# A change to a kernel

A Trainium2 kernel in raw Bass. Each change is traced through the code before it is run; then its result is given, and at the end why.

## The inputs

From the reference program:

~~~python
kernel_name = 'mk_adaln_d1_jaxref_r8_e43f67'
~~~

The reference program's inputs, by name, type and shape:

~~~text
L0_attn_x: float32 [2, 1024, 128]
L0_attn_W_q: float32 [128, 128]
L0_attn_b_q: float32 [128]
L0_attn_W_k: float32 [128, 128]
L0_attn_b_k: float32 [128]
L0_attn_W_v: float32 [128, 128]
L0_attn_b_v: float32 [128]
L0_attn_W_o: float32 [128, 128]
L0_attn_b_o: float32 [128]
L0_ffn_gate_w: float32 [16, 128]
L0_ffn_Wg: float32 [16, 256, 128]
L0_ffn_Wu: float32 [16, 256, 128]
L0_ffn_Wd: float32 [16, 128, 256]
L0_ffn_Ws_g: float32 [256, 128]
L0_ffn_Ws_u: float32 [256, 128]
L0_ffn_Ws_d: float32 [128, 256]
L0_c: float32 [2, 128]
L0_wmod: float32 [128, 768]
~~~

## The kernel

This version passes the check below. Parts that the changes do not touch are left out, as marked.

~~~python
from contextlib import ExitStack
import concourse.bass as bass
from concourse import mybir
P = 128
B, N, D = 2, 1024, 128
H = 16
E, F = 16, 256
CAP = 2 * N // E
FT = F // P
TILES = B * N // P
TPB = N // P
GT = 4
GROUPS = TILES // GT
GPB = GROUPS // B
GN = GT * P
HALF = N // 2
QUARTERS = HALF // P
ROUNDS = CAP // 8
ROWS = 2 * B * E
UNITS = 2 * B
WCOLS = 3 * FT * P
PAIRS = E // 2
WSLOTS = 4
XSLOTS = 2 * UNITS
AHEAD = 6
LN_EPS = 1e-5
F32 = mybir.dt.float32
F32R = mybir.dt.float32r
U32 = mybir.dt.uint32
ALU = mybir.AluOpType
ACT = mybir.ActivationFunctionType
AX_X = mybir.AxisListType.X
EARLY = {"c": (0, B), "bq": (B, B + 1), "eps": (B + 1, B + 2), "wmod": (B + 2, B + 2 + 6 * D)}
ATTN = {"wq": (0, 128), "wk": (128, 256), "wv": (256, 384), "wo": (384, 512), "bv": (512, 640),
        "bo": (640, 768), "gate": (768, 784)}
CONST = {"ident": (0, 128), "flip": (128, 256), "blocks": (256, 384), "heads": (384, 400),
         "dec": (400, 408), "epsdec": (408, 416)}
MOD_SA, MOD_CA, MOD_GA, MOD_SB, MOD_CB, MOD_GB = range(6)
def adaln_moe_block(nc, x, early, attn, bk_row, const, iota, wexp, out):
    xhat_rows = [nc.dram_tensor(f"xhat_rows{b}", [N, D], F32, kind="Internal").ap() for b in range(B)]
    base_rows = [nc.dram_tensor(f"base_rows{b}", [N, D], F32, kind="Internal").ap() for b in range(B)]
# ... lines 42 to 44 left out
    with ctx:
        def sb(name, shape, dt=F32):
            return ctx.enter_context(nc.sbuf_tensor(name, shape, dt))
        def sem(name):
            return ctx.enter_context(nc.semaphore(name))
# ... lines 50 to 75 left out
        gb_diag = sb("gb_diag", [P, B, P])
        gb_row = sb("gb_row", [P, B, D])
        wo_gated = sb("wo_gated", [P, B, D])
        bo_gated = sb("bo_gated", [P, B, D])
# ... lines 80 to 104 left out
        where = sb("where", [ROWS, CAP], U32)
        wheref = sb("wheref", [ROWS, CAP])
        lists = sb("lists", [P, 2, 2, B * E])
        first_wins = sb("first_wins", [P, B * E])
        second_place = sb("second_place", [P, B * E])
        place_gap = sb("place_gap", [P, B * E])
        place_add = sb("place_add", [P, B * E])
        chosen_w = sb("chosen_w", [P, E, B])
        chosen_at = sb("chosen_at", [P, E, B])
        chosen_row = sb("chosen_row", [P, E, B], U32)
        gelu_s = sb("gelu_s", [P, 2, FT, GN])
        up_s = sb("up_s", [P, 2, FT, GN])
        hid_s = sb("hid_s", [P, 2, FT, GN])
        xe = sb("xe", [P, XSLOTS, D])
        xeT = sb("xeT", [P, UNITS, P])
        gelu_e = sb("gelu_e", [P, UNITS, FT, P])
        hid_e = sb("hid_e", [P, UNITS, FT, P])
        weighed = sb("weighed", [P, B, D])
        back = sb("back", [P, B, N], F32R)
        eo_full = sb("eo_full", [P, B, D])
        eo_hi = sb("eo_hi", [P, B, D], F32R)
        eo_lo = sb("eo_lo", [P, B, D], F32R)
        base_sb = sb("base_sb", [P, TILES, D])
        moeT = sb("moeT", [P, GROUPS, GN])
        y_sb = sb("y_sb", [P, TILES, D])
        def col(t, table, name):
            a, b = table[name]
            return t[:, a:b]
        def group(t, g):
            return t[:, g * GT:(g + 1) * GT, :]
        def tiled(p, width=P):
            return p.rearrange("p (t q) -> p t q", q=width)
        ident, flip = col(const_sb, CONST, "ident"), col(const_sb, CONST, "flip")
        blocks, heads = col(const_sb, CONST, "blocks"), col(const_sb, CONST, "heads")
        dec, epsdec = col(const_sb, CONST, "dec"), col(const_sb, CONST, "epsdec")
        eps_col = col(early_sb, EARLY, "eps")
        wmod_at = EARLY["wmod"][0]
        def modulation(j, b):
            return mod[:, j * B + b:j * B + b + 1]
        def gate_col(which, b):
            return gates[:, which, b:b + 1]
        psum = ctx.enter_context(nc.psum_tensor("psum", [P, 8 * GN], F32))
        def banks(i, n=1):
            return psum[:, i * GN:(i + n) * GN]
        q_ps, k_ps, v_ps = banks(0), banks(1), banks(2)
        kv_ps = (banks(3), banks(0))
# ... lines 151 to 157 left out
        def norm_ps(n):
            return t_ps[n % 2] if n < GROUPS else route_ps[n - GROUPS]
        acc = (banks(0), banks(3), banks(5), banks(4))
        room = (banks(1), banks(2), banks(6), banks(7))
        hid_ps = room
        merge_ps = room[3]
        gu_ps, xeT_ps, eo_ps = room[0:2], room[2], room[3]
        x_in = [sem(f"x_in{g}") for g in range(GROUPS)]
        early_in, attn_in, const_in, bk_in = sem("early_in"), sem("attn_in"), sem("const_in"), sem("bk_in")
# ... lines 167 to 170 left out
        rows_in = [sem(f"rows_in{n}") for n in range(XSLOTS)]
        scattered = [sem(f"scattered{b}") for b in range(B)]
        base_in = [sem(f"base_in{b}") for b in range(B)]
        y_out = sem("y_out")
# ... lines 175 to 190 left out
        logit_mm = sem("logit_mm")
        top_done, shift_done, expd_done = sem("top_done"), sem("shift_done"), sem("expd_done")
        total_done, rtotal_done, score_done = sem("total_done"), sem("rtotal_done"), sem("score_done")
        scoresT_mm = sem("scoresT_mm")
        max_done, place_done, strike_done, wheref_done = (sem("max_done"), sem("place_done"), sem("strike_done"),
                                                          sem("wheref_done"))
        lists_mm, merge_steps, flip_mm = sem("lists_mm"), sem("merge_steps"), sem("flip_mm")
        sg_mm, su_mm = sem("sg_mm"), sem("su_mm")
        sgelu_done, sup_done, shid_done, sdown_mm = sem("sgelu_done"), sem("sup_done"), sem("shid_done"), sem("sdown_mm")
        xeT_mm, xeT_done, gu_mm = sem("xeT_mm"), sem("xeT_done"), sem("gu_mm")
        gelu_done, hid_done, eo_mm = sem("gelu_done"), sem("hid_done"), sem("eo_mm")
        weighed_done, lo_done = sem("weighed_done"), sem("lo_done")
        hi_done, back_done, back_mm = sem("hi_done"), sem("back_done"), sem("back_mm")
        moe_act, moe_dve, moeT_mm, y_done = sem("moe_act"), sem("moe_dve"), sem("moeT_mm"), sem("y_done")
        MOD_COPIED, MOD_SCALES = 1, 3
        LISTED, MERGED = 1, 8
        BE = B * E
        def second(u):
            return u // B == 1
        def number(p):
            k, odd = p
            return k * 2 + odd
        def before(p):
            k, odd = p
            return (k, 0) if odd else (k - 1, 1)
        def after(p):
            k, odd = p
            return (k + 1, 0) if odd else (k, 1)
        def x_slot(p, u):
            return p[1] * UNITS + u
        def w_slot(p, u):
            return p[1] * 2 + u // B
        FIRST, LAST = (0, 0), (PAIRS // 2 - 1, 1)
        def same(p, q):
            return isinstance(p[0], int) and p == q
        def all_steps(engine, step):
            for u in range(UNITS):
                step(FIRST, u)
            step(after(FIRST), 0)
            with engine.Fori(0, PAIRS // 2 - 1) as k:
                for u in range(1, UNITS):
                    step((k, 1), u)
                for u in range(UNITS):
                    step((k + 1, 0), u)
                step((k + 1, 1), 0)
            for u in range(1, UNITS):
                step(LAST, u)
        block = ctx.enter_context(nc.Block())
        @block.sync
        def _(sp):
            sp.dma_start(group(x_sb, 0), group(x_v, 0)).then_inc(x_in[0], 16)
            sp.dma_start(early_sb[:, :], early).then_inc(early_in, 16)
            sp.dma_start(group(x_sb, 1), group(x_v, 1)).then_inc(x_in[1], 16)
            sp.dma_start(const_sb[:, :], const).then_inc(const_in, 16)
            sp.dma_start(attn_sb[:, :], attn).then_inc(attn_in, 16)
            sp.dma_start(bk_sb[:, :], bk_row).then_inc(bk_in, 16)
            for g in range(2, GROUPS):
                sp.dma_start(group(x_sb, g), group(x_v, g)).then_inc(x_in[g], 16)
            sp.dma_start(wshared[:, :], wexp[E, :, :]).then_inc(shared_in, 16)
            sp.dma_start(iota_sb[:, :], iota).then_inc(iota_in, 16)
            for n in range(WSLOTS):
                sp.dma_start(wring[:, n, :], wexp[n, :, :]).then_inc(w_in[n], 16)
            for g in range(GROUPS):
                rows = slice((g % GPB) * GN, (g % GPB + 1) * GN)
                sp.wait_ge(x1_done, g + 1)
                sp.dma_start(base_rows[g // GPB][rows, :].rearrange("(t p) d -> p t d", p=P), group(xg, g)).then_inc(base_out, 16)
                sp.wait_ge(xhat_dve, (GROUPS + g + 1) * GT // 2)
                sp.wait_ge(xhat_pool, (GROUPS + g + 1) * GT // 2)
                sp.dma_start(xhat_rows[g // GPB][rows, :].rearrange("(t p) d -> p t d", p=P), group(xhat, g)).then_inc(rows_out, 16)
            with sp.Fori(1, PAIRS // 2) as k:
                for n in range(WSLOTS):
                    sp.wait_ge(eo_mm, (k - 1) * 2 * UNITS + B * (n + 1))
                    sp.dma_start(wring[:, n, :], wexp[bass.ds(k * WSLOTS + n, 1), :, :].rearrange("a p n -> p (a n)")).then_inc(w_in[n], 16)
            for b in range(B):
                sp.wait_ge(scattered[b], 16 * (PAIRS))
                sp.dma_start(base_sb[:, b * TPB:(b + 1) * TPB, :], base_rows[b].rearrange("(t p) d -> p t d", p=P))\
                    .then_inc(base_in[b], 16)
            for g in range(GROUPS):
                sp.wait_ge(y_done, g + 1)
                sp.dma_start(group(out_v, g), group(y_sb, g)).then_inc(y_out, 16)
            sp.wait_ge(y_out, 16 * GROUPS)
        @block.gpsimd
        def _(pool):
            def normalise(n, src):
                g = n % GROUPS
                pool.wait_ge(rstd_done, 2 * n + 2)
                if n >= GROUPS:
                    pool.wait_ge(xT_mm, g + 1)
                for t in range(GT // 2):
                    m = n * GT + t
                    pool.tensor_scalar(xhat[:, g * GT + t, :], src[:, g * GT + t, :], minus_mean[:, m:m + 1], rstd[:, m:m + 1],
                                       op0=ALU.add, op1=ALU.mult).then_inc(xhat_pool, 1)
            for n in range(GROUPS):
                normalise(n, x_sb)
            pool.wait_ge(gated_done, 2)
            for g in range(GROUPS):
                pool.tensor_tensor(group(xg, g), group(x_sb, g),
                                   bo_gated[:, g // GPB:g // GPB + 1, :].to_broadcast([P, GT, D]),
                                   op=ALU.add).then_inc(xg_done, 1)
            pool.wait_ge(gate_steps, 4)
            for b in range(B):
                pool.tensor_scalar(gb_diag[:, b, :], ident, gate_col(1, b), 0.0, op0=ALU.mult, op1=ALU.add).then_inc(gbdiag_done, 1)
            for n in range(GROUPS, 2 * GROUPS):
                normalise(n, xg)
            for c in range(GROUPS):
                for f in range(FT):
                    n = c * FT + f + 1
                    pool.wait_ge(sgelu_done, n)
                    pool.wait_ge(sup_done, n)
                    if c >= 2:
                        pool.wait_ge(sdown_mm, c - 1)
                    pool.tensor_tensor(hid_s[:, c % 2, f, :], gelu_s[:, c % 2, f, :], up_s[:, c % 2, f, :],
                                       op=ALU.mult).then_inc(shid_done, 1)
            def expert_batch(n):
                return n // B, n % B
            def gather(n):
                e, b = expert_batch(n)
                if n >= XSLOTS:
                    pool.wait_ge(xeT_mm, n - XSLOTS + 1)
                pool.indirect_dma_start(
                    out=xe[:, n % XSLOTS, :], out_offset=None, in_=xhat_rows[b],
                    in_offset=bass.IndirectOffsetOnAxis(ap=chosen_row[:, e, b:b + 1], axis=0)).then_inc(rows_in[n % XSLOTS], 16)
            def scatter(n):
                e, b = expert_batch(n)
                if n >= UNITS:
                    pool.wait_ge(scattered[b], 16 * (n // UNITS))
                pool.wait_ge(weighed_done, n // UNITS * B + b + 1)
                pool.indirect_dma_start(
                    out=base_rows[b], out_offset=bass.IndirectOffsetOnAxis(ap=chosen_row[:, e, b:b + 1], axis=0),
                    in_=weighed[:, b, :], in_offset=None, compute_op=ALU.add).then_inc(scattered[b], 16)
            pool.wait_ge(rows_out, 16 * GROUPS)
            pool.wait_ge(base_out, 16 * GROUPS)
            pool.wait_ge(merge_steps, MERGED)
            for n in range(-AHEAD, B * E):
                if n + AHEAD < B * E:
                    gather(n + AHEAD)
                if n >= 1 and not second((n - 1) % UNITS):
                    scatter(n - 1)
        @block.scalar
        def _(act):
            act.wait_ge(early_in, 16)
            act.activation(exp_c[:, :], col(early_sb, EARLY, "c"), ACT.Exp, scale=-1.0).then_inc(exp_c_done, 1)
            def norm_std(n):
                act.wait_ge(moments_done, (n + 1) * GT)
                act.activation(std[:, n * GT:(n + 1) * GT], moments[:, n * GT:(n + 1) * GT, 1], ACT.Sqrt,
                               bias=eps_col).then_inc(std_done, 1)
            def modulated(n, scale, shift):
                g = n % GROUPS
                act.wait_ge(xT_mm, n + 1)
                act.activation(group(hT, g), tiled(norm_ps(n)), ACT.Identity, scale=scale[:, g // GPB:g // GPB + 1],
                               bias=modulation(shift, g // GPB)).then_inc(hT_done, 1)
            def modulated_a(g):
                if g == 0:
                    act.wait_ge(mod_steps, MOD_SCALES)
                modulated(g, scale_a, MOD_SA)
            def query(g):
                act.wait_ge(q_mm, g + 1)
                act.activation(group(qT, g), tiled(q_ps), ACT.Relu, bias=col(early_sb, EARLY, "bq")).then_inc(q_done, 1)
            def key(g):
                act.wait_ge(k_mm, g + 1)
                if g >= 2:
                    act.wait_ge(kv_mm, g - 1)
                act.activation(k_sb[:, g % 2, :, :], tiled(k_ps), ACT.Relu).then_inc(k_done, 1)
# ... lines 354 to 364 left out
            def attention_out(g):
                act.wait_ge(attT_mm, g + 1)
                if g >= 2:
                    act.wait_ge(y_mm, g - 1)
                act.activation(attT[:, g % 2, :, :], tiled(attT_ps), ACT.Copy).then_inc(attT_done, 1)
            def modulated_b(g):
                modulated(GROUPS + g, scale_b, MOD_SB)
# ... lines 372 to 383 left out
            for b in range(B):
                act.wait_ge(shift_done, (b + 1) * GPB)
                at = slice(b * TPB, (b + 1) * TPB)
                act.activation(expd[:, at, :], shifted[:, at, :], ACT.Exp).then_inc(expd_done, 1)
            act.wait_ge(gb_mm, 1)
            act.activation(gb_row[:, :, :], tiled(gb_ps[:, 0:B * D]), ACT.Copy).then_inc(gbrow_done, 1)
            for c in range(GROUPS):
                for f in range(FT):
                    n = c * FT + f + 1
                    act.wait_ge(sg_mm, n)
                    if c >= 2:
                        act.wait_ge(shid_done, n - 2 * FT)
                    act.activation(gelu_s[:, c % 2, f, :], hid_ps[f], ACT.Gelu).then_inc(sgelu_done, 1)
                    act.wait_ge(su_mm, n)
                    act.activation(up_s[:, c % 2, f, :], hid_ps[FT + f], ACT.Copy).then_inc(sup_done, 1)
            def evacuate_x(p, u):
                b = u % B
                act.wait_ge(xeT_mm, number(p) * UNITS + u + 1)
                act.activation(xeT[:, u, :], xeT_ps[:, u * P:(u + 1) * P], ACT.Identity,
                               scale=scale_b[:, b:b + 1], bias=modulation(MOD_SB, b)).then_inc(xeT_done, 1)
            def gelu(p, u):
                act.wait_ge(gu_mm, number(p) * UNITS + u + 1)
                act.activation(gelu_e[:, u, :, :], tiled(gu_ps[u % 2][:, 0:F]), ACT.Gelu).then_inc(gelu_done, 1)
            def high_part(p, u):
                b = u % B
                act.wait_ge(eo_mm, number(p) * UNITS + u + 1)
                if not same(p, FIRST):
                    act.wait_ge(back_mm, number(before(p)) * B + b + 1)
                act.activation(eo_hi[:, b, :], eo_ps[:, 0:D], ACT.Copy,
                               scale=chosen_w[:, bass.ds(number(p) * 2 + 1, 1), b]).then_inc(hi_done, 1)
                act.activation(eo_full[:, b, :], eo_ps[:, 0:D], ACT.Copy,
                               scale=chosen_w[:, bass.ds(number(p) * 2 + 1, 1), b]).then_inc(hi_done, 1)
            def step(p, u):
                if u + 1 < UNITS:
                    evacuate_x(p, u + 1)
                elif not same(p, LAST):
                    evacuate_x(after(p), 0)
                gelu(p, u)
                if u == 3:
                    high_part(p, 2)
                elif u == 0 and not same(p, FIRST):
                    high_part(before(p), 3)
            def gate_moe(g):
                act.wait_ge(back_mm, B * (PAIRS - 1) + g // GPB + 1)
                act.activation(moeT[:, g, :], acc[g], ACT.Copy, scale=gate_col(1, g // GPB)).then_inc(moe_act, 1)
            act.wait_ge(merge_steps, MERGED)
            evacuate_x(FIRST, 0)
            all_steps(act, step)
            high_part(LAST, UNITS - 1)
            for g in range(GROUPS - 1):
                gate_moe(g)
        @block.vector
        def _(dve):
            dve.memset(ones[:, :], 1.0).then_inc(ones_set, 1)
            dve.wait_ge(ones_set, 1)
            dve.tensor_copy(ones_two[:, :], ones[0:2, 0:P]).then_inc(ones_set, 1)
            def norm_stats(n, src):
                g = n % GROUPS
                for t in range(GT):
                    dve.bn_stats(stats[:, n * GT + t, :], src[:, g * GT + t, :]).then_inc(stats_done, 1)
                for t in range(GT):
                    dve.wait_ge(stats_done, n * GT + t + 1)
                    dve.bn_aggr(moments[:, n * GT + t, :], stats[:, n * GT + t, :]).then_inc(moments_done, 1)
            def normalise(n, src):
# ... lines 448 to 456 left out
                for t in range(GT // 2, GT):
                    m = n * GT + t
                    dve.tensor_scalar(xhat[:, g * GT + t, :], src[:, g * GT + t, :], minus_mean[:, m:m + 1], rstd[:, m:m + 1],
                                      op0=ALU.add, op1=ALU.mult).then_inc(xhat_dve, 1)
            dve.wait_ge(x_in[0], 16)
            norm_stats(0, x_sb)
# ... lines 463 to 482 left out
            dve.scalar_tensor_tensor(bk_parts[:, :], bk_sb[:, 0:D], bk_sb[:, D + 1:D + 2], bk_rest[:, :],
                                     op0=ALU.mult, op1=ALU.add).then_inc(bk_steps, 1)
            dve.wait_ge(x_in[2], 16)
            norm_stats(2, x_sb)
# ... lines 487 to 492 left out
            dve.wait_ge(gate_steps, 3)
            dve.scalar_tensor_tensor(gates[:, :, :], gate_sign[:, :, :], -1.0, gate_size[:, :, :], op0=ALU.add, op1=ALU.mult)\
                .then_inc(gate_steps, 1)
            dve.wait_ge(gate_steps, 4)
# ... lines 497 to 509 left out
            def heads_of(b):
                dve.wait_ge(kv_mm, (b + 1) * GPB)
                dve.tensor_copy(ksum[:, b:b + 1], kv_ps[b][:, D:D + 1]).then_inc(ksum_done, 1)
                dve.wait_ge(ksum_done, b + 1)
                dve.scalar_tensor_tensor(kv_full[:, b, :], col(attn_sb, ATTN, "bv"), ksum[:, b:b + 1],
                                         kv_ps[b][:, 0:D], op0=ALU.mult, op1=ALU.add).then_inc(kvfull_done, 1)
                dve.tensor_scalar_mul(kv_heads[:, b, D:D + H], heads, ksum[:, b:b + 1]).then_inc(kv_done, 1)
                dve.wait_ge(kvfull_done, b + 1)
                dve.tensor_tensor(kv_heads[:, b, 0:D], kv_full[:, b, :], blocks, op=ALU.mult).then_inc(kv_done, 1)
            for g in range(GROUPS):
                if g >= 2:
                    dve.wait_ge(kv_mm, g - 1)
                dec_g = dec[:, (g % GPB) * GT:(g % GPB + 1) * GT].unsqueeze(2)
                dve.tensor_copy(v_sb[:, g % 2, :, D:D + 1], dec_g).then_inc(v_done, 1)
                dve.wait_ge(v_mm, g + 1)
                dve.tensor_tensor(v_sb[:, g % 2, :, 0:D], tiled(v_ps), dec_g.to_broadcast([P, GT, D]),
                                  op=ALU.mult).then_inc(v_done, 1)
                if g == GPB:
                    heads_of(0)
            def divide(g):
                s = g % 2
                dve.wait_ge(o_mm, g + 1)
                if g >= 2:
                    dve.wait_ge(attT_mm, g - 1)
                eps_g = epsdec[:, (g % GPB) * GT:(g % GPB + 1) * GT]
                o = tiled(o_ps[s], 256)
                dve.tensor_tensor(den[:, s, :, :], o[:, :, D:D + H], eps_g.unsqueeze(2).to_broadcast([P, GT, H]),
                                  op=ALU.add).then_inc(den_done, 1)
                dve.wait_ge(den_done, g + 1)
                dve.reciprocal(rden[:, s, :, :], den[:, s, :, :]).then_inc(rden_done, 1)
# ... lines 540 to 544 left out
            def residual(g):
                dve.wait_ge(y_mm, g + 1)
                dve.wait_ge(xg_done, g + 1)
                dve.tensor_tensor(group(xg, g), group(xg, g), tiled(y_ps[g % 2]), op=ALU.add).then_inc(x1_done, 1)
                dve.wait_ge(x1_done, g + 1)
            def soften_in(g):
                at = slice(g * GT, (g + 1) * GT)
                logits = tiled(route_ps[g][:, 0:GT * E], E)
                dve.wait_ge(logit_mm, g + 1)
                dve.tensor_reduce(top[:, at], logits, axis=AX_X, op=ALU.max).then_inc(top_done, 1)
                dve.wait_ge(top_done, g + 1)
                dve.tensor_tensor(shifted[:, at, :], logits, top[:, at].unsqueeze(2).to_broadcast([P, GT, E]),
                                  op=ALU.subtract).then_inc(shift_done, 1)
            def soften_out():
                for b in range(B):
                    at = slice(b * TPB, (b + 1) * TPB)
                    dve.wait_ge(expd_done, b + 1)
                    dve.tensor_reduce(total[:, at], expd[:, at, :], axis=AX_X, op=ALU.add).then_inc(total_done, 1)
                dve.wait_ge(total_done, B)
                dve.reciprocal(rtotal[:, :], total[:, :]).then_inc(rtotal_done, 1)
# ... lines 565 to 573 left out
            for g in range(GROUPS):
                residual(g)
                norm_stats(GROUPS + g, xg)
                if g < GPB:
                    divide(g + 2)
                    normalise(GROUPS + g, xg)
# ... lines 580 to 587 left out
            for r in range(ROUNDS):
                at = slice(8 * r, 8 * r + 8)
                now, then = work[:, r % 2, :] if r else scoresT_ps[0:ROWS, :], work[:, (r + 1) % 2, :]
                if r:
                    dve.wait_ge(strike_done, r)
# ... lines 593 to 605 left out
            flipped = merge_ps[:, 4 * BE:6 * BE].rearrange("p (k r) -> p k r", k=2)
            def by_batch(a):
                return a.rearrange("p (b e) -> p b e", b=B)
            dve.tensor_scalar_add(second_place[:, :], flipped[:, 1, :], float(HALF)).then_inc(merge_steps, 1)
            dve.tensor_tensor(first_wins[:, :], lists[:, 0, 0, :], flipped[:, 0, :], op=ALU.is_ge).then_inc(merge_steps, 1)
            dve.wait_ge(merge_steps, LISTED + 1)
            dve.tensor_tensor(place_gap[:, :], lists[:, 1, 0, :], second_place[:, :], op=ALU.subtract).then_inc(merge_steps, 1)
            dve.tensor_tensor(chosen_w[:, :, :].rearrange("p e b -> p b e"), by_batch(lists[:, 0, 0, :]),
                              by_batch(flipped[:, 0, :]), op=ALU.max).then_inc(merge_steps, 1)
            dve.wait_ge(merge_steps, LISTED + 3)
            dve.tensor_tensor(place_add[:, :], place_gap[:, :], first_wins[:, :], op=ALU.mult).then_inc(merge_steps, 1)
            dve.wait_ge(merge_steps, LISTED + 5)
            for chosen in (chosen_row, chosen_at):
                dve.tensor_tensor(chosen[:, :, :].rearrange("p e b -> p b e"), by_batch(second_place[:, :]),
                                  by_batch(place_add[:, :]), op=ALU.add).then_inc(merge_steps, 1)
            def way_back(p, b):
                if not same(p, FIRST):
                    dve.wait_ge(back_mm, number(before(p)) * B + b + 1)
                dve.tensor_scalar(back[:, b, :], iota_sb[:, :], chosen_at[:, bass.ds(number(p) * 2 + 1, 1), b], None,
                                  op0=ALU.is_equal).then_inc(back_done, 1)
            def hidden(p, u):
                dve.wait_ge(gelu_done, number(p) * UNITS + u + 1)
                dve.tensor_tensor(hid_e[:, u, :, :], gelu_e[:, u, :, :], tiled(gu_ps[u % 2][:, F:2 * F]),
                                  op=ALU.mult).then_inc(hid_done, 1)
            def take_out(p, u):
                b = u % B
                w = chosen_w[:, bass.ds(number(p) * 2 + u // B, 1), b]
                if second(u):
                    dve.wait_ge(hi_done, (number(p) * B + b + 1) * 2)
                    dve.tensor_tensor(eo_lo[:, b, :], eo_full[:, b, :], eo_hi[:, b, :].bitcast(F32),
                                      op=ALU.subtract).then_inc(lo_done, 1)
                else:
                    if not same(p, FIRST):
                        dve.wait_ge(scattered[b], number(p) * 16)
                    dve.wait_ge(eo_mm, number(p) * UNITS + u + 1)
                    dve.scalar_tensor_tensor(weighed[:, b, :], eo_ps[:, 0:D], w, gb_row[:, b, :],
                                             op0=ALU.mult, op1=ALU.mult).then_inc(weighed_done, 1)
            def step(p, u):
                hidden(p, u)
                if u:
                    take_out(p, u - 1)
                elif not same(p, FIRST):
                    take_out(before(p), UNITS - 1)
                if second(u):
                    way_back(p, u % B)
            dve.wait_ge(iota_in, 16)
            dve.wait_ge(gbrow_done, 1)
            dve.wait_ge(merge_steps, MERGED)
            all_steps(dve, step)
            take_out(LAST, UNITS - 1)
            dve.wait_ge(back_mm, B * (PAIRS))
            dve.tensor_scalar_mul(moeT[:, GROUPS - 1, :], acc[GROUPS - 1], gate_col(1, B - 1)).then_inc(moe_dve, 1)
            for g in range(GROUPS):
                if g % GPB == 0:
                    dve.wait_ge(base_in[g // GPB], 16)
                dve.wait_ge(moeT_mm, g + 1)
                dve.tensor_tensor(group(y_sb, g), group(base_sb, g), tiled(room[g]), op=ALU.add).then_inc(y_done, 1)
        @block.tensor
        def _(pe):
            pe.wait_ge(ones_set, 1)
            for _ in range(WARM):
                pe.matmul(warm_ps, ones[:, 0:P], ones[:, :], start=True, stop=True)
            pe.wait_ge(silu_steps, 3)
            pe.wait_ge(early_in, 16)
            for j in range(6):
                last = pe.matmul(mod_ps[:, j * B:(j + 1) * B], early_sb[:, wmod_at + j * D:wmod_at + (j + 1) * D],
                                 silu_c[:, :], start=True, stop=True)
            last.then_inc(mod_mm, 1)
            def transposes(n):
                g = n % GROUPS
                pe.wait_ge(xhat_pool, (n + 1) * GT // 2)
                for t in range(GT):
                    if t == GT // 2:
                        pe.wait_ge(xhat_dve, (n + 1) * GT // 2)
                    last = pe.transpose(norm_ps(n)[:, t * P:(t + 1) * P], xhat[:, g * GT + t, :], ident)
                last.then_inc(xT_mm, 1)
            def query(g):
                pe.wait_ge(hT_done, g + 1)
                if g:
                    pe.wait_ge(q_done, g)
                pe.matmul(tiled(q_ps), col(attn_sb, ATTN, "wq"), group(hT, g), start=True, stop=True).then_inc(q_mm, 1)
            def key(g):
                if g:
                    pe.wait_ge(k_done, g)
                pe.matmul(tiled(k_ps), ones_two[:, :], bk_parts[:, :].unsqueeze(1).to_broadcast([2, GT, D]), start=True, stop=False)
                for t in range(GT):
                    last = pe.matmul(k_ps[:, t * D:(t + 1) * D], hT[:, g * GT + t, :], col(attn_sb, ATTN, "wk"),
                                     start=False, stop=t == GT - 1)
                last.then_inc(k_mm, 1)
            def value(g):
                if g:
                    pe.wait_ge(v_done, 2 * g)
                for t in range(GT):
                    last = pe.matmul(v_ps[:, t * D:(t + 1) * D], hT[:, g * GT + t, :], col(attn_sb, ATTN, "wv"),
                                     start=True, stop=True)
                last.then_inc(v_mm, 1)
            def sum_kv(g):
                pe.wait_ge(k_done, g + 1)
                pe.wait_ge(v_done, 2 * g + 2)
                if g == GPB:
                    pe.wait_ge(q_done, GROUPS)
                for t in range(GT):
                    n = (g % GPB) * GT + t
                    last = pe.matmul(kv_ps[g // GPB][:, 0:D + 1], k_sb[:, g % 2, t, :], v_sb[:, g % 2, t, :],
                                     start=n == 0, stop=n == TPB - 1)
                last.then_inc(kv_mm, 1)
# ... lines 712 to 733 left out
            def attend(g):
                b = g // GPB
                if g % GPB == 0:
                    pe.wait_ge(kv_done, 2 * b + 2)
                if g == 0:
# ... lines 739 to 748 left out
            def turn_attention(g):
                pe.wait_ge(att_done, g + 1)
                pe.wait_ge(hT_done, GROUPS)
                if g:
                    pe.wait_ge(attT_done, g)
                for t in range(GT):
                    last = pe.transpose(attT_ps[:, t * P:(t + 1) * P], att[:, g % 2, t, :], ident)
                last.then_inc(attT_mm, 1)
            def project(g):
                pe.wait_ge(attT_done, g + 1)
                if g < 2:
                    pe.wait_ge(kvfull_done, g + 1)
                else:
                    pe.wait_ge(x1_done, g - 1)
                for t in range(GT):
                    last = pe.matmul(y_ps[g % 2][:, t * D:(t + 1) * D], attT[:, g % 2, t, :], wo_gated[:, g // GPB, :],
                                     start=True, stop=True)
                last.then_inc(y_mm, 1)
            def route(g):
                pe.wait_ge(hT_done, GROUPS + g + 1)
                for t in range(GT):
                    last = pe.matmul(route_ps[g][:, t * E:(t + 1) * E], hT[:, g * GT + t, :], col(attn_sb, ATTN, "gate"),
                                     start=True, stop=True)
                last.then_inc(logit_mm, 1)
            def shared_gate(c, f):
                if c:
                    pe.wait_ge(sgelu_done, (c - 1) * FT + f + 1)
                pe.matmul(tiled(hid_ps[f]), wshared[:, f * P:(f + 1) * P], group(hT, c), start=True, stop=True).then_inc(sg_mm, 1)
            def shared_up(c, f):
                if c:
                    pe.wait_ge(sup_done, (c - 1) * FT + f + 1)
                pe.matmul(tiled(hid_ps[FT + f]), wshared[:, (FT + f) * P:(FT + f + 1) * P], group(hT, c),
                          start=True, stop=True).then_inc(su_mm, 1)
            def shared_down(c):
                pe.wait_ge(shid_done, (c + 1) * FT)
                for f in range(FT):
                    last = pe.matmul(acc[c], wshared[:, (2 * FT + f) * P:(2 * FT + f + 1) * P], hid_s[:, c % 2, f, :],
                                     start=f == 0, stop=False, skip_group_check=True)
                last.then_inc(sdown_mm, 1)
# ... lines 788 to 844 left out
            shared_down(GROUPS - 2)
            shared_down(GROUPS - 1)
            def turn(p, u, first=False):
                pe.wait_ge(rows_in[x_slot(p, u)], (p[0] + 1) * 16)
                if not first:
                    pe.wait_ge(xeT_done, number(p) * UNITS + u)
                pe.transpose(xeT_ps[:, u * P:(u + 1) * P], xe[:, x_slot(p, u), :], ident).then_inc(xeT_mm, 1)
            def gate_up(p, u):
                if u % B == 0:
                    pe.wait_ge(w_in[w_slot(p, u)], (p[0] + 1) * 16)
                pe.wait_ge(xeT_done, number(p) * UNITS + u + 1)
                for j in range(2 * FT):
                    last = pe.matmul(gu_ps[u % 2][:, j * P:(j + 1) * P], wring[:, w_slot(p, u), j * P:(j + 1) * P], xeT[:, u, :],
                                     start=True, stop=True)
                last.then_inc(gu_mm, 1)
            def down(p, u):
                pe.wait_ge(hid_done, number(p) * UNITS + u + 1)
                if u == 0:
                    if not same(p, FIRST):
                        pe.wait_ge(hi_done, number(p) * B * 2)
                elif second(u - 1):
                    pe.wait_ge(hi_done, (number(p) * B + u - B) * 2)
                else:
                    pe.wait_ge(weighed_done, number(p) * B + u)
                for f in range(FT):
                    last = pe.matmul(eo_ps[:, 0:D], hid_e[:, u, f, :],
                                     wring[:, w_slot(p, u), (2 * FT + f) * P:(2 * FT + f + 1) * P], start=f == 0, stop=f == FT - 1)
                last.then_inc(eo_mm, 1)
            def put_back(p, b):
                pe.wait_ge(lo_done, number(p) * B + b + 1)
                pe.wait_ge(back_done, number(p) * B + b + 1)
                for k, part in enumerate((eo_hi, eo_lo)):
                    for c in range(GPB):
                        last = pe.matmul(acc[b * GPB + c], part[:, b, :], back[:, b, c * GN:(c + 1) * GN],
                                         start=False, stop=same(p, LAST) and k == 1, skip_group_check=True)
                last.then_inc(back_mm, 1)
            def step(p, u):
                if u + 1 < UNITS:
                    turn(p, u + 1)
                elif not same(p, LAST):
                    turn(after(p), 0)
                gate_up(p, u)
                if u:
                    down(p, u - 1)
                elif not same(p, FIRST):
                    down(before(p), UNITS - 1)
                if u < B and not same(p, FIRST):
                    put_back(before(p), u)
            pe.wait_ge(merge_steps, MERGED)
            turn(FIRST, 0, first=True)
            all_steps(pe, step)
            put_back(LAST, 0)
            down(LAST, UNITS - 1)
            def token_major(g):
                for t in range(GT):
                    last = pe.transpose(room[g][:, t * P:(t + 1) * P], moeT[:, g, t * P:(t + 1) * P], ident)
                last.then_inc(moeT_mm, 1)
            put_back(LAST, 1)
            for g in range(GROUPS - 1):
                pe.wait_ge(moe_act, g + 1)
                token_major(g)
            pe.wait_ge(moe_dve, 1)
            token_major(3)
WARM = 3
LATE_ROUND = 10
def kernel(L0_attn_x, L0_attn_W_q, L0_attn_b_q, L0_attn_W_k, L0_attn_b_k, L0_attn_W_v, L0_attn_b_v, L0_attn_W_o,
# ... lines 911 to 916 left out
    def a(v):
        return np.asarray(v)
    def wide(v):
        return np.broadcast_to(a(v)[None, :], (P, D))
    early = np.concatenate([a(L0_c).T, a(L0_attn_b_q)[:, None], np.full((P, 1), LN_EPS, f32), a(L0_wmod)], axis=1)
    attn = np.concatenate([a(L0_attn_W_q).T, a(L0_attn_W_k).T, a(L0_attn_W_v).T, a(L0_attn_W_o).T,
                           wide(L0_attn_b_v), wide(L0_attn_b_o), a(L0_ffn_gate_w).T], axis=1)
    bk_row = np.concatenate([np.tile(a(L0_attn_b_k), (2, 1)), np.array([[1, 0], [-1, 1]], f32)], axis=1)
# ... lines 925 to 927 left out
    const = np.concatenate([
        eye, eye[:, ::-1], (block_of[:, None] == block_of[None, :]).astype(f32),
        (block_of[:, None] == np.arange(H)[None, :]).astype(f32),
        decay.reshape(TPB, P).T, (f32(1e-6) / decay).astype(f32).reshape(TPB, P).T], axis=1)
    iota = np.tile(np.arange(N, dtype=f32), (P, 1))
    def expert_layout(wg, wu, wd):
        n = wg.shape[0]
        gate_up = np.concatenate([wg.transpose(0, 2, 1), wu.transpose(0, 2, 1)], axis=2)
        down = wd.transpose(0, 2, 1).reshape(n, FT, P, D).transpose(0, 2, 1, 3).reshape(n, P, FT * D)
        return np.concatenate([gate_up, down], axis=2)
    wexp = np.concatenate([expert_layout(a(L0_ffn_Wg), a(L0_ffn_Wu), a(L0_ffn_Wd)),
                           expert_layout(a(L0_ffn_Ws_g)[None], a(L0_ffn_Ws_u)[None], a(L0_ffn_Ws_d)[None])], axis=0)
    arrays = {"in_x": a(L0_attn_x), "in_early": early, "in_attn": attn, "in_bk_row": bk_row, "in_const": const,
              "in_iota": iota, "in_wexp": wexp}
    arrays = {k: np.ascontiguousarray(v) for k, v in arrays.items()}
    nc = bacc.Bacc("TRN2", target_bir_lowering=False, num_devices=1)
    args = [nc.dram_tensor(k, v.shape, F32, kind="ExternalInput").ap() for k, v in arrays.items()]
    args.append(nc.dram_tensor("out_y", (B, N, D), F32, kind="ExternalOutput").ap())
    adaln_moe_block(nc, *args)
    r = run_bass_kernel_spmd(nc, [arrays], core_ids=[0])
    return r.results[0]["out_y"]
~~~

## The check

Each version is built for the chip and then run in the instruction-level simulator with its race detector on. The run must end, and the outputs must be finite and agree with the reference within bounds. A version can fail by a data race, a semaphore race, a deadlock, NaN or inf, wrong values, a read of memory that it has not written, or a refusal by the build. The simulator fills memory that was never written with NaN and refuses most reads of bytes that still belong to an earlier tile.

## Change 1, to the kernel above

~~~diff
--- before.py
+++ after.py
@@ -20,6 +20,7 @@
 UNITS = 2 * B
 WCOLS = 3 * FT * P
 PAIRS = E // 2
+PRODUCTS = PAIRS // 2 + 1
 WSLOTS = 4
 XSLOTS = 2 * UNITS
 AHEAD = 6
@@ -119,7 +120,7 @@
         xeT = sb("xeT", [P, UNITS, P])
         gelu_e = sb("gelu_e", [P, UNITS, FT, P])
         hid_e = sb("hid_e", [P, UNITS, FT, P])
-        weighed = sb("weighed", [P, B, D])
+        weighed = sb("weighed", [P, 2, B, D])
         back = sb("back", [P, B, N], F32R)
         eo_full = sb("eo_full", [P, B, D])
         eo_hi = sb("eo_hi", [P, B, D], F32R)
@@ -205,8 +206,6 @@
         MOD_COPIED, MOD_SCALES = 1, 3
         LISTED, MERGED = 1, 8
         BE = B * E
-        def second(u):
-            return u // B == 1
         def number(p):
             k, odd = p
             return k * 2 + odd
@@ -223,17 +222,26 @@
         FIRST, LAST = (0, 0), (PAIRS // 2 - 1, 1)
         def same(p, q):
             return isinstance(p[0], int) and p == q
+        def by_product(p, u):
+            return u >= B and (p[1] == 1 or same(p, FIRST))
+        def products_before(p):
+            return 0 if same(p, FIRST) else p[0] + 1
+        def scatters_before(p, u):
+            k, odd = p
+            return u // B if same(p, FIRST) else k * 3 + odd * 2 + u // B - 1
         def all_steps(engine, step):
             for u in range(UNITS):
                 step(FIRST, u)
-            step(after(FIRST), 0)
+            for u in range(B):
+                step(after(FIRST), u)
             with engine.Fori(0, PAIRS // 2 - 1) as k:
-                for u in range(1, UNITS):
+                for u in range(B, UNITS):
                     step((k, 1), u)
                 for u in range(UNITS):
                     step((k + 1, 0), u)
-                step((k + 1, 1), 0)
-            for u in range(1, UNITS):
+                for u in range(B):
+                    step((k + 1, 1), u)
+            for u in range(B, UNITS):
                 step(LAST, u)
         block = ctx.enter_context(nc.Block())
         @block.sync
@@ -262,7 +270,7 @@
                     sp.wait_ge(eo_mm, (k - 1) * 2 * UNITS + B * (n + 1))
                     sp.dma_start(wring[:, n, :], wexp[bass.ds(k * WSLOTS + n, 1), :, :].rearrange("a p n -> p (a n)")).then_inc(w_in[n], 16)
             for b in range(B):
-                sp.wait_ge(scattered[b], 16 * (PAIRS))
+                sp.wait_ge(scattered[b], 16 * (E - PRODUCTS))
                 sp.dma_start(base_sb[:, b * TPB:(b + 1) * TPB, :], base_rows[b].rearrange("(t p) d -> p t d", p=P))\
                     .then_inc(base_in[b], 16)
             for g in range(GROUPS):
@@ -310,22 +318,24 @@
                 pool.indirect_dma_start(
                     out=xe[:, n % XSLOTS, :], out_offset=None, in_=xhat_rows[b],
                     in_offset=bass.IndirectOffsetOnAxis(ap=chosen_row[:, e, b:b + 1], axis=0)).then_inc(rows_in[n % XSLOTS], 16)
-            def scatter(n):
-                e, b = expert_batch(n)
-                if n >= UNITS:
-                    pool.wait_ge(scattered[b], 16 * (n // UNITS))
-                pool.wait_ge(weighed_done, n // UNITS * B + b + 1)
+            def scatter(p, u):
+                e, b = number(p) * 2 + u // B, u % B
+                if scatters_before(p, u):
+                    pool.wait_ge(scattered[b], 16 * scatters_before(p, u))
+                pool.wait_ge(weighed_done, scatters_before(p, u) * B + b + 1)
                 pool.indirect_dma_start(
                     out=base_rows[b], out_offset=bass.IndirectOffsetOnAxis(ap=chosen_row[:, e, b:b + 1], axis=0),
-                    in_=weighed[:, b, :], in_offset=None, compute_op=ALU.add).then_inc(scattered[b], 16)
+                    in_=weighed[:, u // B, b, :], in_offset=None, compute_op=ALU.add).then_inc(scattered[b], 16)
             pool.wait_ge(rows_out, 16 * GROUPS)
             pool.wait_ge(base_out, 16 * GROUPS)
             pool.wait_ge(merge_steps, MERGED)
             for n in range(-AHEAD, B * E):
                 if n + AHEAD < B * E:
                     gather(n + AHEAD)
-                if n >= 1 and not second((n - 1) % UNITS):
-                    scatter(n - 1)
+                if n >= 1:
+                    i, u = (n - 1) // UNITS, (n - 1) % UNITS
+                    if not by_product((i // 2, i % 2), u):
+                        scatter((i // 2, i % 2), u)
         @block.scalar
         def _(act):
             act.wait_ge(early_in, 16)
@@ -408,7 +418,7 @@
                 b = u % B
                 act.wait_ge(eo_mm, number(p) * UNITS + u + 1)
                 if not same(p, FIRST):
-                    act.wait_ge(back_mm, number(before(p)) * B + b + 1)
+                    act.wait_ge(back_mm, (products_before(p) - 1) * B + b + 1)
                 act.activation(eo_hi[:, b, :], eo_ps[:, 0:D], ACT.Copy,
                                scale=chosen_w[:, bass.ds(number(p) * 2 + 1, 1), b]).then_inc(hi_done, 1)
                 act.activation(eo_full[:, b, :], eo_ps[:, 0:D], ACT.Copy,
@@ -419,12 +429,13 @@
                 elif not same(p, LAST):
                     evacuate_x(after(p), 0)
                 gelu(p, u)
-                if u == 3:
-                    high_part(p, 2)
-                elif u == 0 and not same(p, FIRST):
-                    high_part(before(p), 3)
+                if u == UNITS - 1:
+                    if by_product(p, u - 1):
+                        high_part(p, u - 1)
+                elif u == 0 and not same(p, FIRST) and by_product(before(p), UNITS - 1):
+                    high_part(before(p), UNITS - 1)
             def gate_moe(g):
-                act.wait_ge(back_mm, B * (PAIRS - 1) + g // GPB + 1)
+                act.wait_ge(back_mm, B * (PRODUCTS - 1) + g // GPB + 1)
                 act.activation(moeT[:, g, :], acc[g], ACT.Copy, scale=gate_col(1, g // GPB)).then_inc(moe_act, 1)
             act.wait_ge(merge_steps, MERGED)
             evacuate_x(FIRST, 0)
@@ -620,7 +631,7 @@
                                   by_batch(place_add[:, :]), op=ALU.add).then_inc(merge_steps, 1)
             def way_back(p, b):
                 if not same(p, FIRST):
-                    dve.wait_ge(back_mm, number(before(p)) * B + b + 1)
+                    dve.wait_ge(back_mm, (products_before(p) - 1) * B + b + 1)
                 dve.tensor_scalar(back[:, b, :], iota_sb[:, :], chosen_at[:, bass.ds(number(p) * 2 + 1, 1), b], None,
                                   op0=ALU.is_equal).then_inc(back_done, 1)
             def hidden(p, u):
@@ -630,15 +641,16 @@
             def take_out(p, u):
                 b = u % B
                 w = chosen_w[:, bass.ds(number(p) * 2 + u // B, 1), b]
-                if second(u):
-                    dve.wait_ge(hi_done, (number(p) * B + b + 1) * 2)
+                if by_product(p, u):
+                    dve.wait_ge(hi_done, (products_before(p) * B + b + 1) * 2)
                     dve.tensor_tensor(eo_lo[:, b, :], eo_full[:, b, :], eo_hi[:, b, :].bitcast(F32),
                                       op=ALU.subtract).then_inc(lo_done, 1)
                 else:
                     if not same(p, FIRST):
-                        dve.wait_ge(scattered[b], number(p) * 16)
+                        other_slot = u >= B or (p[1] == 1 and not same(p, after(FIRST)))
+                        dve.wait_ge(scattered[b], (scatters_before(p, u) - other_slot) * 16)
                     dve.wait_ge(eo_mm, number(p) * UNITS + u + 1)
-                    dve.scalar_tensor_tensor(weighed[:, b, :], eo_ps[:, 0:D], w, gb_row[:, b, :],
+                    dve.scalar_tensor_tensor(weighed[:, u // B, b, :], eo_ps[:, 0:D], w, gb_row[:, b, :],
                                              op0=ALU.mult, op1=ALU.mult).then_inc(weighed_done, 1)
             def step(p, u):
                 hidden(p, u)
@@ -646,14 +658,14 @@
                     take_out(p, u - 1)
                 elif not same(p, FIRST):
                     take_out(before(p), UNITS - 1)
-                if second(u):
+                if by_product(p, u):
                     way_back(p, u % B)
             dve.wait_ge(iota_in, 16)
             dve.wait_ge(gbrow_done, 1)
             dve.wait_ge(merge_steps, MERGED)
             all_steps(dve, step)
             take_out(LAST, UNITS - 1)
-            dve.wait_ge(back_mm, B * (PAIRS))
+            dve.wait_ge(back_mm, B * PRODUCTS)
             dve.tensor_scalar_mul(moeT[:, GROUPS - 1, :], acc[GROUPS - 1], gate_col(1, B - 1)).then_inc(moe_dve, 1)
             for g in range(GROUPS):
                 if g % GPB == 0:
@@ -859,20 +871,19 @@
                 last.then_inc(gu_mm, 1)
             def down(p, u):
                 pe.wait_ge(hid_done, number(p) * UNITS + u + 1)
-                if u == 0:
-                    if not same(p, FIRST):
-                        pe.wait_ge(hi_done, number(p) * B * 2)
-                elif second(u - 1):
-                    pe.wait_ge(hi_done, (number(p) * B + u - B) * 2)
-                else:
-                    pe.wait_ge(weighed_done, number(p) * B + u)
+                if u or not same(p, FIRST):
+                    q, v = (p, u - 1) if u else (before(p), UNITS - 1)
+                    if by_product(q, v):
+                        pe.wait_ge(hi_done, (products_before(q) * B + v % B + 1) * 2)
+                    else:
+                        pe.wait_ge(weighed_done, scatters_before(q, v) * B + v % B + 1)
                 for f in range(FT):
                     last = pe.matmul(eo_ps[:, 0:D], hid_e[:, u, f, :],
                                      wring[:, w_slot(p, u), (2 * FT + f) * P:(2 * FT + f + 1) * P], start=f == 0, stop=f == FT - 1)
                 last.then_inc(eo_mm, 1)
             def put_back(p, b):
-                pe.wait_ge(lo_done, number(p) * B + b + 1)
-                pe.wait_ge(back_done, number(p) * B + b + 1)
+                pe.wait_ge(lo_done, products_before(p) * B + b + 1)
+                pe.wait_ge(back_done, products_before(p) * B + b + 1)
                 for k, part in enumerate((eo_hi, eo_lo)):
                     for c in range(GPB):
                         last = pe.matmul(acc[b * GPB + c], part[:, b, :], back[:, b, c * GN:(c + 1) * GN],
@@ -888,7 +899,7 @@
                     down(p, u - 1)
                 elif not same(p, FIRST):
                     down(before(p), UNITS - 1)
-                if u < B and not same(p, FIRST):
+                if u < B and not same(p, FIRST) and by_product(before(p), B):
                     put_back(before(p), u)
             pe.wait_ge(merge_steps, MERGED)
             turn(FIRST, 0, first=True)
~~~

### Trace

1. The hunks, in order.
- `PRODUCTS = PAIRS // 2 + 1` = 5, with PAIRS = 8.
- `weighed` becomes [P, 2, B, D]: one more KiB per partition, slot index `u // B`.
- `second` goes; `by_product`, `products_before` and `scatters_before` come in. `all_steps` now unrolls units 0 and 1 of pair (0,1) before the loop; the loop starts at u = 2 of (k,1).
- sync: final wait on `scattered[b]` becomes 16 * 11.
- gpsimd: `scatter(p, u)`, new counts on `scattered` and `weighed_done`, reads slot `u // B`.
- scalar: `high_part` only for products; `back_mm` counts.
- vector: `way_back`, `take_out`, `step`, final `back_mm` wait; new `other_slot`.
- tensor: `down` and `put_back` counts; condition for `put_back`.

2. Which units are products? `u >= B and (p[1] == 1 or same(p, FIRST))` gives second halves of pairs 0, 1, 3, 5, 7: five per batch, equal to PRODUCTS. Scatters per batch are 16 - 5 = 11, and sync waits for 176. `products_before`: FIRST 0; (0,1) 1; (1,0) 2; (1,1) 2; (2,0) 3; LAST = (3,1) 4. A hand count agrees at each.

3. `scatters_before`, by hand: (0,1) u<2 is 0+2+0-1 = 1; (1,0) u<2 is 3-1 = 2, u>=2 is 3; (1,1) u<2 is 4; (2,0) u<2 is 5; LAST u<2 is 10, so the total is 11. This matches the emitted scatters. `weighed_done` after the write of unit (p,u) is `scatters_before * B + b + 1`: FIRST gives 1, 2; (0,1) gives 3, 4; (1,0) gives 5, 6, 7, 8. The vector engine increments in that order, so the pool's counts hold.

4. Loop shape and symbolic pairs. `Fori(0, 3)` takes k = 0, 1, 2. Emitted: FIRST u 0..3, (0,1) u 0..1; the body does (k,1) u 2..3, (k+1,0) u 0..3, (k+1,1) u 0..1; the tail does LAST u 2..3. All 32 units are covered once. `same` is false for a symbolic first element. Does this break `by_product`? `before((k+1,1))` is (k+1,0), never FIRST, so false is right. `before((0,1))` is FIRST with integers in the static prefix, so both FIRST put-backs, at u = 0 and u = 1, are emitted. That is what the longer prefix serves.

5. Product chain. `high_part((0,1), 2)` waits `back_mm >= (1-1)*2+0+1 = 1`, the FIRST product of batch 0. For (1,1) it is 3, product 1 of batch 0. `hi_done` reaches (products_before*2+b+1)*2 after both activations; `take_out` and the following `down` wait on it. `put_back` waits `lo_done` and `back_done` with the same count, and the vector engine increments `back_done` only in product units. `way_back((k,1), b)` waits for the preceding product's `back_mm` before overwriting `back[:, b, :]`. The final waits of 2*5 and 2*4+b+1 agree. These close.

6. `eo_ps` is overwritten by each `down`. Before it, the wait is on `hi_done` for a product or on `weighed_done` for a scattered unit. For u = 0 of (1,0) the predecessor is (0,1) u=3, a product: (1*2+1+1)*2 = 8, which is both batches of two products, two increments each. Closed.

7. Reuse of `weighed`. The write is `weighed[:, u // B, b, :]`; the reader is the scatter's DMA, whose completion raises `scattered[b]` by 16. The guard is `(scatters_before(p, u) - other_slot) * 16`, where `other_slot` is true for u >= B, or for odd pairs other than (0,1).
- (1,0) u=0: waits 32. Slot 0 was last read by scatter 2, from (0,1). Right.
- (1,0) u=2: waits (3-1)*16 = 32, first use of slot 1. Safe.
- (1,1) u=0: waits (4-1)*16 = 48. Slot 0's last reader is (1,0) u=0, the third scatter. Right.
- (2,0) u=2: waits 80. Slot 1's last reader was the fourth scatter, at 64. Safe.
- (0,1) u=0: `take_out` is called from static step ((0,1), 1), p = (0,1) in integers, `other_slot` false, waits 16. Right.

8. (0,1) u=1: where is its `take_out` called? `step(p, u)` calls `take_out(p, u - 1)`, so it comes from step u = 2, the first step inside the loop: `for u in range(B, UNITS): step((k, 1), u)`. There p[0] is the loop variable. `same(p, after(FIRST))` is false because `isinstance(p[0], int)` fails, so `other_slot` is true. The wait is (k*3 + 2 + 0 - 1 - 1)*16 = 48k. For k = 1 it is 48, right for (1,1). For k = 0 it is 0, while 16 is needed: slot 0, batch 1 was last filled by FIRST u=1 and is read by the first batch 1 scatter.

9. Does something else order that scatter's read before the write of `weighed[:, 0, 1, :]`? The vector engine's only earlier `scattered` wait in this stretch is for batch 0, at (0,1) u=0. Pool's `scatter((0,1), 1)` waits `scattered[1] >= 16` but also `weighed_done >= 4`, an increment made by the very write in question; it comes after. Pool's `scatter((0,1), 0)` waits on `scattered[0]` only. The write's other wait is `eo_mm >= 6`, whose chain goes back through gathers. Step u=2 also needs `gelu_done >= 7`, so the gather of unit 6, issued at n = 0; the scatter of FIRST u=1 is issued at n = 2. Even the gather of unit 8 is issued before that scatter. Tensor and scalar engines never wait on `scattered`.

10. Could queue order help? The gathers involved precede the scatter on the pool queue, and the Trainium skill's DMA page says that two DMAs through one engine are not ordered and that the completion semaphore is the ordering available. `weighed_done >= 2` orders the first write before the scatter, not the scatter's read before the second write. The pair is unordered whatever the speeds, although several units' work lies between them in time.

11. Remaining places. Could a deadlock appear first? Vector waits on `scattered` always concern units several positions back, already issuable by pool; `gather(n + 6)` waits `xeT_mm >= n - 1`, which needs nothing later. No cycle. `scattered[b]` has one DMA in flight at a time, because each scatter waits for the previous count, so its waits are not ambiguous. Indices `u // B` stay in 0..1. The extra buffer is 1 KiB; the SBUF total cannot be formed from the printed lines.

12. Weighing: counts, products and PSUM reuse agree. The one fault is the first trip of the loop, where the exception for pair (0,1) is not recognised with a symbolic k, leaving the vector write into `weighed[:, 0, 1, :]` unordered against the FIRST scatter's DMA read. The missing edge exists on every schedule; a physical overlap is only possible, so the values might well come out right. The forecast is that the race detector reports a data race on `weighed`.

Verdict before the run: it fails with a data race (chance of passing: 6 in 100).

### Result

The version failed with a data race.

~~~text
RaceCondition: Single-core race (core 0)
WRITE(weighed) without proper synchronization with prior op READ(weighed) that updates scattered1 to 16, but this WRITE only waited on scattered1 >= 0. The prior op is SDMA packets on SWDGE queue 0 (qPoolDynamic) engines 0,1,2,3,4,5,6,7,8,9,10,11,12,13,14,15 (#10 on engine 0).
Prior Instruction I-256 :  PL DMACopy out=[dt.float32@base_rows1_set:[[128, 1024], [1, 128]]] in=[dt.float32@weighed_set+128:[[512, 128], [1, 128]], dt.uint32@chosen_row_set+1:[[32, 128], [1, 1]], R[Pool_last_index_254]] queue=qPoolDynamic mode=Copy oob_is_err=True cce_op=AluOpType.add single_packet=False ant_dge_precooked=False  update:S[scattered1]+=16
Current Instruction I-1158 : DVE TensorScalarPtr out=[dt.float32@weighed_set+128:[[512, 128], [1, 128]]] in=[dt.float32@psum_set+3584:[[4096, 128], [1, 128]], dt.float32@chosen_w_set:R[DVE_tmp_1167][[32, 128], [2, 1]], dt.float32@gb_row_set+128:[[256, 128], [1, 128]]] op0=AluOpType.mult reverse0=False op1=AluOpType.mult reverse1=False apply_transpose=False is_tensor_scalar_addr=False is_scalar_tensor_tensor=True is_tensor_tensor_scan=False negate_second_output=False  update:S[weighed_done]++1
~~~

## Trying a fix

Steps 8 and 9 found it: the write I-1158 at `weighed_set+128`, slot 0 of batch 1, waits `scattered1 >= 0` where I-256, the FIRST scatter, reaches 16. One more unrolled step makes `take_out((0,1), 1)` static and keeps the looser slot waits.

~~~diff
--- before.py
+++ after.py
@@ -233,14 +233,14 @@
             for u in range(UNITS):
                 step(FIRST, u)
-            for u in range(B):
+            for u in range(B + 1):
                 step(after(FIRST), u)
             with engine.Fori(0, PAIRS // 2 - 1) as k:
-                for u in range(B, UNITS):
+                for u in range(B + 1, UNITS):
                     step((k, 1), u)
                 for u in range(UNITS):
                     step((k + 1, 0), u)
-                for u in range(B):
+                for u in range(B + 1):
                     step((k + 1, 1), u)
-            for u in range(B, UNITS):
+            for u in range(B + 1, UNITS):
                 step(LAST, u)
         block = ctx.enter_context(nc.Block())
~~~

The static step gives `other_slot` false, so the write waits for 16. Inside the loop the same unit has pair index k + 1 and waits 48(k + 1), the count of its slot's last reader. The 32 steps remain covered once and in order. LAST u=2 becomes symbolic, but nothing in that step tests for LAST. A fault hidden behind the first race is the remaining risk; the recounted waits make it small. Chance of passing: 89 in 100.

The patched version passed the check.

The run confirms that making step u=2 of pair (0,1) static removes the race and that the check finds no second fault behind it, with LAST u=2 now inside the loop; the patched version was not run on a chip. It cures the fault: the missing wait now exists, the later odd pairs keep their waits, and `weighed` keeps both slots. It gives up nothing of the change; the printed code shows no other place to mend.

## Why change 1 failed

The deciding rule is from the Trainium skill's DMA page: only the full completion increment shows that a DMA is done. Before the change the wait was `number(p) * 16`, with no exception for a pair, so it came to 16 for (0,1) even when traced with the loop variable.

On a chip, a late scatter could add the new rows at the old indices. Overlap is possible, not certain, and not run.

The trace in hindsight. The forecast was right. Step 8 decided it, and the message confirms the buffer, the slot and batch, the semaphore and the value 0. Steps 9 and 10 ruled out other orderings through `eo_mm`, `gelu_done`, the gathers and the pool queue, and the result bears that out. Recounted, the values of 16, 32, 48 and 80 in step 7 hold, as do the 11 scatters and 5 products. The no-deadlock and count checks of steps 5 and 11 fit with the patched version, which keeps those lines. No step rested on left-out lines for the verdict.

To carry over. Where a semaphore count has a special case tested by comparing a pair with a constant, check for each call, including calls delayed by one unit, whether it is traced outside the loop with integers or inside with the loop variable, and compute the wait on the trip in which the special case falls, here the first.
